# A change to a kernel

A Trainium2 kernel in raw Bass. Each change is traced through the code before it is run; then its result is given, and at the end why.

## The inputs

From the reference program:

~~~python
kernel_name = 'mk_adj_preln_d1_adj_r2_95023a'
_drawn_inputs = setup_inputs
def setup_inputs(seed: int=0):
    np.random.seed(seed)
    _w = jnp.asarray
    def _rec_inputs():
        import jax
        import jax.numpy as jnp
        _gk = jax.random.key(seed)
        x = -1.394e-06 + 0.9999 * jax.random.normal(jax.random.fold_in(_gk, 1), (4096, 256), jnp.float32)
        _a = jax.random.bernoulli(jax.random.fold_in(_gk, 2), 0.000976562, (4096, 4096))
        _a = jnp.logical_or(_a, jnp.swapaxes(_a, -1, -2))
        _a = jnp.logical_or(_a, jnp.eye(4096, dtype=bool))
        adj = _a
        return (x, adj)
    x, adj = _rec_inputs()
    def _L0_gnn_setup():
        import jax, jax.numpy as jnp
        import numpy as np
        import math
        N = 4096
        D_IN = 256
        LOCAL_D = 256
        GLOBAL_D = 256
        key = jax.random.key(seed)
        ks = jax.random.split(key, 16)
        s = 1.0 / math.sqrt(D_IN)
        adj = jax.random.bernoulli(ks[0], 0.01, (N, N))
        adj = adj | jnp.eye(N, dtype=bool)
        return {'adj_matrix': adj, 'x': jax.random.normal(ks[1], (N, D_IN), jnp.float32), 'masked_x': jax.random.normal(ks[2], (N, D_IN), jnp.float32), 'Wlq': jax.random.normal(ks[3], (D_IN, LOCAL_D), jnp.float32) * s, 'Wlk': jax.random.normal(ks[4], (D_IN, LOCAL_D), jnp.float32) * s, 'Wlv': jax.random.normal(ks[5], (D_IN, D_IN), jnp.float32) * s, 'blv': jax.random.normal(ks[6], (D_IN,), jnp.float32) * 0.01, 'Wgq': jax.random.normal(ks[7], (D_IN, GLOBAL_D), jnp.float32) * s, 'Wgk': jax.random.normal(ks[8], (D_IN, GLOBAL_D), jnp.float32) * s, 'Wgv': jax.random.normal(ks[9], (D_IN, D_IN), jnp.float32) * s, 'bgv': jax.random.normal(ks[10], (D_IN,), jnp.float32) * 0.01, 'Wes': jax.random.normal(ks[11], (D_IN, 1), jnp.float32) * s, 'Wev': jax.random.normal(ks[12], (D_IN, D_IN), jnp.float32) * s, 'bev': jax.random.normal(ks[13], (D_IN,), jnp.float32) * 0.01}
    _L0_gnn_all = _L0_gnn_setup()
    _L0_gnn_in = {k: v for k, v in _L0_gnn_all.items() if k in ('masked_x', 'Wlq', 'Wlk', 'Wlv', 'blv', 'Wgq', 'Wgk', 'Wgv', 'bgv', 'Wes', 'Wev', 'bev')}
    del _L0_gnn_all
    return {'x': x, 'adj': adj, 'L0_gnn_masked_x': _L0_gnn_in['masked_x'], 'L0_gnn_Wlq': _L0_gnn_in['Wlq'], 'L0_gnn_Wlk': _L0_gnn_in['Wlk'], 'L0_gnn_Wlv': _L0_gnn_in['Wlv'], 'L0_gnn_blv': _L0_gnn_in['blv'], 'L0_gnn_Wgq': _L0_gnn_in['Wgq'], 'L0_gnn_Wgk': _L0_gnn_in['Wgk'], 'L0_gnn_Wgv': _L0_gnn_in['Wgv'], 'L0_gnn_bgv': _L0_gnn_in['bgv'], 'L0_gnn_Wes': _L0_gnn_in['Wes'], 'L0_gnn_Wev': _L0_gnn_in['Wev'], 'L0_gnn_bev': _L0_gnn_in['bev']}
def setup_inputs(seed=0):
    import zlib
    import numpy as np
    out = dict(_drawn_inputs(seed))
    spreads = {}
    factors = {'L0_gnn_blv': 8.0,
     'L0_gnn_Wgq': 4.893,
     'L0_gnn_Wgk': 5.133,
     'L0_gnn_Wgv': 2.667,
     'L0_gnn_bgv': 8.0,
     'L0_gnn_bev': 64.0}
    for name, (base, spread) in spreads.items():
        noise = np.random.default_rng([zlib.crc32(name.encode()), seed]).standard_normal(out[name].shape)
        drawn = base * np.exp(spread * noise) if base else spread * noise
        out[name] = jnp.asarray(drawn.astype(out[name].dtype))
    for name, factor in factors.items():
        out[name] = (out[name] * factor).astype(out[name].dtype)
    return out
~~~

## The kernel

This version passes the check below. Parts that the changes do not touch are left out, as marked.

~~~python
from contextlib import ExitStack
import concourse.bass as bass
from concourse import mybir
P = 128
F32, F16, U8, I32 = mybir.dt.float32, mybir.dt.float16, mybir.dt.uint8, mybir.dt.int32
ALU, ACT = mybir.AluOpType, mybir.ActivationFunctionType
AX_X = mybir.AxisListType.X
BLOCK = 512
CPB = BLOCK // P
GROUP = 2 * BLOCK
CPG = GROUP // P
H_SCALE = 2.0 ** 10
Q_TOP = 2.0 ** 12
W_SCALE = 2.0 ** 14
V_SCALE = 2.0 ** 10
LN_P_SCALE = 10.397207708399179
EPS = 1e-5
MASKED = 1e9
TINY = 1e-18
def build(nc, x, adj, mxT, mx, WlqT, WlkT, Wlv, blv, WgqT, WgkT, Wgv, bgv, Wes, Wev, bev, out):
    N, D = x.shape
    T = N // P
    NB = N // BLOCK
    NG = N // GROUP
    DC = D // P
    NP = T // 2
    NPER = NP * NG
    PC = 12
    QH = 3
    LAG_E = 5
    LAG_V = 6
    NS = 5
    NPT = 3
    NBI = 3
    XG = 4
    LAST = 2 * NG * (NP - 1)
    END = LAST - 4
    SCALE = float(D) ** -0.5
# ... lines 39 to 44 left out
    with ExitStack() as ctx:
        def sb(name, shape, dt=F32):
            return ctx.enter_context(nc.sbuf_tensor(name, shape, dt))
        def psum(name, shape, dt=F32):
            return ctx.enter_context(nc.psum_tensor(name, shape, dt))
        def sem(name):
            return ctx.enter_context(nc.semaphore(name))
        ps_x = psum("ps_x", [P, 2, BLOCK])
        ps_v = psum("ps_v", [P, BLOCK])
        ps_w = psum("ps_w", [P, BLOCK])
        ps_u = psum("ps_u", [P, 2, 2 * D])
        ps_q = psum("ps_q", [P, 2, 2 * D])
# ... lines 57 to 62 left out
        hT = sb("hT", [P, T, 2 * DC, P], F16)
        hW = sb("hW", [P, NG, 3, 2, BLOCK], F16)
        v_rows = sb("v_rows", [P, T, 2 * D], F16)
        h_rows = v_rows
# ... lines 67 to 70 left out
        h32 = p_base[:, :].rearrange("p (g j d) -> p g j d", g=2, j=CPB)
# ... lines 72 to 75 left out
        bias = sb("bias", [P, NBI, 2, BLOCK])
# ... lines 77 to 95 left out
        q_hl = sb("q_hl", [P, 2, 7, P], F16)
        qT = sb("qT", [P, 2, 2 * 7, P], F16)
        xm = sb("xm", [P, 2, 2, D])
        wgv_sb = xm[:, 0]
        g_sb = xm[:, 1]
        t_sb = sb("t_sb", [P, 2, D])
        wlv_sb = t_sb[:, :]
        r_base = sb("r_base", [P, 2 * D])
        r12 = r_base[:, :].rearrange("p (t d) -> p t d", t=2)
# ... lines 105 to 118 left out
        ones32 = sb("ones32", [P, P])
        eps_sb = sb("eps_sb", [P, 1])
        xbarT = sb("xbarT", [P, DC])
        st6 = sb("st6", [P, XG, CPB, 6])
        mv = sb("mv", [P, XG, CPB, 2])
        sd = sb("sd", [P, XG, CPB])
        rs_h = sb("rs_h", [P, XG, CPB])
        nb_h = sb("nb_h", [P, XG, CPB])
# ... lines 127 to 131 left out
        rmax = sb("rmax", [P, 2])
        rclamp = sb("rclamp", [P, 2])
        rpow = sb("rpow", [P, 2])
        cq = sb("cq", [P, 2, 2])
# ... lines 136 to 163 left out
        s_x = [sem(f"s_x{i}") for i in range(XG)]
        s_hT = [sem(f"s_hT{i}") for i in range(NB)]
        s_qT = [sem(f"s_qT{i}") for i in range(2)]
# ... lines 167 to 175 left out
        s_const = sem("s_const")
        s_bn, s_mv, s_sd, s_rs, s_nb = (sem(n) for n in ("s_bn", "s_mv", "s_sd", "s_rs", "s_nb"))
        s_h, s_hhi, s_hlo = sem("s_h"), sem("s_hhi"), sem("s_hlo")
        s_x0_half, s_q0 = sem("s_x0_half"), sem("s_q0")
        s_mps, s_m = sem("s_mps"), sem("s_m")
        s_wtop, s_wsum, s_wcl, s_wscale, s_vunit, s_whi, s_wlo = (
            sem(n) for n in ("s_wtop", "s_wsum", "s_wcl", "s_wscale", "s_vunit", "s_whi", "s_wlo"))
# ... lines 183 to 185 left out
        s_q, s_rowscale, s_cq, s_invc, s_big, s_gsc = (
            sem(n) for n in ("s_q", "s_rowscale", "s_cq", "s_invc", "s_big", "s_gsc"))
        s_qf, s_qs, s_qhi, s_qlo = (sem(n) for n in ("s_qf", "s_qs", "s_qhi", "s_qlo"))
# ... lines 189 to 204 left out
        def plain(g, c, b, hl):
            return hT[:, (2 * g + b) * CPB:(2 * g + b + 1) * CPB, hl * DC + c, :]
        def mixed(g, f, hl):
            return hW[:, g, f, hl]
        A21, A22, A11, A12, S1, S2, S3, S4 = range(8)
        def ring(count, size):
            return 16 * (count // size + 1)
# ... lines 212 to 215 left out
        V_AT = {2: (0,), 3: (1, 2), 4: (3,), 5: (4, 5), 6: (6,), 7: (7, 8), 8: (9,), 9: tuple(range(10, 16))}
        BIAS_AT = {2: (0, 1), 3: (2,), 4: (3,), 5: (4,), 6: (5,), 7: (6,)}
        OUT_AT = {2: (0,), 3: (1,), 4: (2,), 5: (3,), 6: (4,)}
        X_AT = {1: (4, 5), 2: (6,), 3: (7,)}
        Q1_AT = 7
        HALVES = 3
        WARM = 9
        WARM_2 = 6
        VLAG = 1
        G_AT = 5
        G_COPY = 7
        V_G = max(n for n in range(sum(len(V_AT.get(b, ())) for b in range(G_AT + 1))) if n % 3 == 0)
        def rows_done(g):
            return g + 1 + min(g + 1, HALVES)
        def hT_full(k):
            return 32 if k < HALVES else 16
        def v_bank(n):
            return (ps_u[:, 1], ps_q[:, 1], ps_q[:, 0])[n % 3]
        def p_rows(u):
            if u < END:
                return p_hl[:, u % 2]
            k = (u - END) % 5
            return p_hl[:, k] if k < 2 else p_more[:, (2 * NPER - 3 + k - 2) % NBI]
# ... lines 239 to 242 left out
        def mx_home(n):
            return mx_homes[(n - QH) % 4]
        def scale_steps(n):
            return 3 * min(n, QH) + 5 * max(n - QH, 0)
        def t_rows(n):
            return end_rows[:, 0] if n == NP - 2 else t_sb[:, :, :]
        def turned(u):
            return (s_pT[u % NPT], ring(u, NPT)) if u < LAST else (s_pT_end[u - LAST], 16)
        @block.sync
        def _(sp):
            def load_x(g):
                if g >= XG:
                    sp.wait_ge(s_h, CPB * (g - XG + 1))
                    sp.wait_ge(s_bn, CPB * (g - XG + 1))
                if g == 0:
                    sp.dma_start(xg[:, 0, 0:2], x_groups[0][:, 0:2]).then_inc(s_x0_half, 16)
                    return
                sp.dma_start(xg[:, g % XG], x_groups[g]).then_inc(s_x[g % XG], 16)
            def transpose_h(g):
                if g < HALVES:
                    for i in range(2):
                        sp.wait_ge(s_hlo, 2 * g + i + 1)
                        k = g * CPB + 2 * i
                        sp.dma_start_transpose(hT[:, k:k + 2].rearrange("p k c q -> p (k c) q"),
                                               h_rows[:, k:k + 2].rearrange("p k d -> p (k d)")).then_inc(s_hT[g], 16)
                    return
                sp.wait_ge(s_hhi, rows_done(g))
                sp.wait_ge(s_hlo, rows_done(g))
                sp.dma_start_transpose(
                    hT[:, g * CPB:(g + 1) * CPB].rearrange("p k c q -> p (k c) q"),
                    h_rows[:, g * CPB:(g + 1) * CPB].rearrange("p k d -> p (k d)")).then_inc(s_hT[g], 16)
            def transpose_q(n):
                if n == 0:
                    sp.wait_ge(s_q0, 2)
                else:
                    sp.wait_ge(s_qlo, n)
                if n >= 2:
                    sp.wait_ge(s_p4, NG * (n - 1))
                    sp.wait_ge(s_p7, NG * (n - 1))
                if NG * n >= PC:
                    sp.dma_start_transpose(qT[:, n % 2], q_hl[:, :, :, :].rearrange("p a f d -> p (a f d)")
                                           ).then_inc(s_qT[n % 2], 16)
                else:
                    sp.dma_start_transpose(qT[:, n % 2, 0:8],
                                           q_hl[:, :, :, :].rearrange("p a f d -> p (a f d)")[:, 0:8 * P]
                                           ).then_inc(s_qT[n % 2], 16)
# ... lines 289 to 298 left out
            def load_adj(p):
                if p >= 2:
                    sp.wait_ge(s_bias, 2 * (p - 1))
                n, g = p // NG, p % NG
                sp.dma_start(adj8[:, p % 2], adj_pairs[n][:, :, g * GROUP:(g + 1) * GROUP]).then_inc(s_adj[p % 2], 16)
            def load_mxT_q(n):
                if n == 1:
                    sp.dma_start(mxT_f[:, :, :, :], mxT_pairs[n]).then_inc(s_mxq1, 16)
                    return
                if n >= 2:
                    sp.wait_ge(s_q, n)
                    sp.wait_ge(s_side, 1)
                sp.dma_start(mxT_q[:, :, :, :], mxT_pairs[n]).then_inc(s_mxq, 16)
# ... lines 312 to 333 left out
            def load_rows(n):
# ... lines 335 to 342 left out
                sp.dma_start(xm[:, 0], x_pairs[n]).then_inc(s_xm, 16)
                sp.dma_start(xm[:, 1], mx_pairs[n]).then_inc(s_xm, 16)
            def store(n):
                sp.wait_ge(s_fin, n + 1)
                sp.dma_start(out_pairs[n], t_rows(n)).then_inc(s_out, 16)
            def cols(w):
                return w.rearrange("(c p) d -> p c d", p=P)
            load_x(0)
            sp.dma_start(wq_t, cols(WlqT)).then_inc(s_wqk, 16)
            sp.dma_start(wk_t, cols(WlkT)).then_inc(s_wqk, 16)
            sp.dma_start(xg[:, 0, 2:4], x_groups[0][:, 2:4]).then_inc(s_x[0], 16)
            load_mxT_q(0)
            load_x(1)
            load_mxT_q(1)
            sp.dma_start(wlv_sb, cols(Wlv)).then_inc(s_wlv, 16)
            load_x(2)
            for g in range(NB):
                transpose_h(g)
                if g == 0:
                    transpose_q(0)
                    load_adj(0)
                    load_x(3)
                if g == 1:
                    load_adj(1)
                for k in X_AT.get(g, ()):
# ... lines 368 to 419 left out
        def _(pool):
            nc.gpsimd.memset(ones16[:, :], 1.0).then_inc(s_const, 1)
            nc.gpsimd.memset(ones32[:, :], 1.0).then_inc(s_const, 1)
            nc.gpsimd.memset(eps_sb[:, :], EPS / H_SCALE ** 2).then_inc(s_const, 1)
            def h_low(g):
                if g < HALVES:
                    for i in range(2):
                        pool.wait_ge(s_hhi, 2 * g + i + 1)
                        k = g * CPB + 2 * i
                        nc.gpsimd.tensor_tensor(h_rows[:, k:k + 2, D:2 * D], h32[:, g % 2, 2 * i:2 * i + 2],
                                                h_rows[:, k:k + 2, 0:D], ALU.subtract).then_inc(s_hlo, 1)
                    return
                pool.wait_ge(s_h, CPB * (g + 1))
                nc.gpsimd.tensor_copy(h_rows[:, g * CPB:(g + 1) * CPB, 0:D], h32[:, g % 2]).then_inc(s_hhi, 1)
                pool.wait_ge(s_hhi, rows_done(g))
                nc.gpsimd.tensor_tensor(h_rows[:, g * CPB:(g + 1) * CPB, D:2 * D], h32[:, g % 2],
                                        h_rows[:, g * CPB:(g + 1) * CPB, 0:D], ALU.subtract).then_inc(s_hlo, 1)
# ... lines 437 to 443 left out
            def split(src, hi, lo, done):
                pool.wait_ge(s_tw, step[0])
                nc.gpsimd.tensor_copy(hi, src).then_inc(s_tw, 1)
                step[0] += 1
                pool.wait_ge(s_tw, step[0])
                nc.gpsimd.tensor_tensor(lo, src, hi, ALU.subtract).then_inc(done, 1)
            def keys_t1(g):
                for b in (2 * g, 2 * g + 1):
                    pool.wait_ge(s_hT[b], hT_full(b))
                if g:
                    pool.wait_ge(s_t4, g)
                forms(twv[:, 0], plain(g, 0, 1, 0), plain(g, 0, 1, 1), ALU.add)
                forms(twv[:, 0], twv[:, 0], plain(g, 0, 0, 0), ALU.subtract)
# ... lines 457 to 545 left out
            pool.wait_ge(s_xm_end, 32)
            nc.gpsimd.tensor_tensor(edge_rows[:, 1], edge_rows[:, 1], edge_rows[:, 0], ALU.add).then_inc(s_rest_end, 1)
            pool.wait_ge(s_e_end, 2)
            nc.gpsimd.tensor_tensor(edge_rows[:, 0], end_rows[:, 3], edge_rows[:, 0], ALU.add).then_inc(s_rest_end, 1)
        @block.scalar
        def _(act):
            def h_deviation(g):
                b = g % XG
                act.wait_ge(s_mv, CPB * (g + 1))
                if g == 0:
                    act.wait_ge(s_const, 3)
                if g >= XG:
                    act.wait_ge(s_rs, g - XG + 1)
                nc.scalar.activation(sd[:, b], mv[:, b, :, 1], ACT.Sqrt, bias=eps_sb[:, 0:1],
                                     scale=1.0 / H_SCALE ** 2).then_inc(s_sd, 1)
            def h_apply(g):
                b = g % XG
                act.wait_ge(s_nb, g + 1)
                if g >= 2:
                    act.wait_ge(s_hlo, rows_done(g - 2))
                for j in range(CPB):
                    nc.scalar.activation(h32[:, g % 2, j], xg[:, b, j], ACT.Relu, bias=nb_h[:, b, j:j + 1],
                                         scale=rs_h[:, b, j:j + 1]).then_inc(s_h, 1)
                    if g < HALVES and j % 2:
                        h_high_half(g, j // 2)
            def h_high_half(g, i):
                act.wait_ge(s_h, CPB * g + 2 * i + 2)
                k = g * CPB + 2 * i
                nc.scalar.activation(h_rows[:, k:k + 2, 0:D], h32[:, g % 2, 2 * i:2 * i + 2], ACT.Copy
                                     ).then_inc(s_hhi, 1)
            def q_high_first():
                act.wait_ge(s_cq, 1)
                for t, at in ((0, A11), (1, A21)):
                    nc.scalar.activation(q4[:, 0, at:at + 2], ps_q[:, t, 0:D].rearrange("p (c d) -> p c d", c=DC),
                                         ACT.Copy, scale=cq[:, 0, t:t + 1]).then_inc(s_qf, 1)
            def q_keep():
                act.wait_ge(s_q, 2)
                nc.scalar.activation(f32q[:, 0:4].rearrange("p (t c) d -> p t c d", t=2)[:, ::-1],
                                     ps_u[:, 0].rearrange("p (t c d) -> p t c d", t=2, c=DC), ACT.Copy
                                     ).then_inc(s_qf, 1)
            def v_high(n):
                act.wait_ge(s_vp, n + 1)
# ... lines 588 to 590 left out
            def q_scale(n):
                act.wait_ge(s_cq, n + 1)
                act.wait_ge(s_gsc, n + 1)
                if n >= 2:
                    act.wait_ge(s_qlo, n - 1)
                for t, at in ((1, A21), (0, A11)):
                    rows = f32q[:, at:at + 2] if n == 1 else ps_q[:, t, 0:D].rearrange("p (c d) -> p c d", c=DC)
                    scale = cqs[:, t:t + 1] if n >= QH else cq[:, n % 2, t:t + 1]
                    nc.scalar.activation(f32q[:, at:at + 2], rows, ACT.Copy, scale=scale).then_inc(s_qf, 1)
            def weights_high():
                act.wait_ge(s_nscale, 1)
                act.wait_ge(s_gev, 5)
                nc.scalar.activation(m_hl[:, 0], mge[:, :, :], ACT.Copy, scale=nscale[:, 0:1]).then_inc(s_mwhi, 1)
            def wev_high():
                act.wait_ge(s_mwlo, 1)
                act.wait_ge(s_q, QH)
                nc.scalar.activation(wev_hl[:, 0], wev_sb[:, :, :], ACT.Copy, scale=nscale[:, 1:2]).then_inc(s_wvhi, 1)
            def mx_high(n):
                act.wait_ge(s_mscale, n - QH + 1)
                act.wait_ge(s_qT[(n - 1) % 2], ring(n - 1, 2))
                for t in range(2):
                    nc.scalar.activation(mx_rows[:, t], mx_rows[:, t], ACT.Copy, scale=mscale[:, t:t + 1]).then_inc(s_ms, 1)
                act.wait_ge(s_ms, 2 * (n - QH + 1))
                nc.scalar.activation(mx_hl[:, :, 0], mx_rows, ACT.Copy).then_inc(s_mhi, 1)
            def q_high(n):
                if n >= 1:
                    act.wait_ge(s_qT[(n - 1) % 2], ring(n - 1, 2))
                if NG * n >= PC:
                    act.wait_ge(s_qs, 4 * (n - PC // NG + 1))
                    nc.scalar.activation(q_hl[:, 0], f32q[:, 1:8], ACT.Copy).then_inc(s_qhi, 1)
                else:
                    act.wait_ge(s_qf, 2 * n + 3)
                    nc.scalar.activation(q4[:, 0], f32q[:, 0:4], ACT.Copy).then_inc(s_qhi, 1)
            q4 = q_hl[:, :, :, :].rearrange("p a f d -> p (a f d)")[:, 0:8 * P].rearrange("p (a f d) -> p a f d", a=2, d=P)
# ... lines 625 to 657 left out
            def p_high(u):
# ... lines 659 to 668 left out
                elif u >= 2:
                    act.wait_ge(*turned(u - 2))
                nc.scalar.activation(p_rows(u)[:, 0], s32[:, p % NS, t], ACT.Copy).then_inc(s_phi, 1)
            h_deviation(0)
            act.wait_ge(s_mps, 1)
            nc.scalar.activation(m_sb, ps_pro.rearrange("p (c d) -> p c d", c=DC), ACT.Copy,
                                 scale=SCALE).then_inc(s_m, 1)
            for g in range(NB):
                h_apply(g)
                if g + 1 < NB:
                    h_deviation(g + 1)
                if g == 0:
                    q_high_first()
                    q_keep()
                if g == 1:
                    act.wait_ge(s_wscale, 1)
                    nc.scalar.activation(w_hl[:, 0], wlv_sb, ACT.Copy, scale=w_scale[:, 0:1]).then_inc(s_whi, 1)
                if g == G_COPY:
                    act.wait_ge(s_mps, 2)
# ... lines 688 to 740 left out
        def _(pe):
# ... lines 742 to 750 left out
            def project(n, width):
                if n == 0:
                    pe.wait_ge(s_mxq, 16)
                elif n == 1:
                    pe.wait_ge(s_mxq1, 16)
                elif n == 2:
                    pe.wait_ge(s_mxq, 32)
                else:
                    pe.wait_ge(s_mT, 16 * (n - QH + 1))
                    if n == QH:
                        pe.wait_ge(s_mwlo, 1)
                if n >= 2:
                    pe.wait_ge(s_qf, 2 * n + 1)
                if n == 2:
                    pe.wait_ge(s_vlo, T // 2)
                    pe.wait_ge(s_gev, 4)
                if n >= 4:
                    pe.wait_ge(s_c2, 2 * (n - 3))
                if n >= QH:
                    split_product(n, m_hl, width).then_inc(s_q, 1)
                    return
                src = mxT_f if n == 1 else mxT_q
                for t in range(2):
                    for c in range(DC):
                        bank = ps_u[:, 0, t * D:(t + 1) * D] if n == 1 else ps_q[:, t, 0:width]
                        last = nc.tensor.matmul(bank, src[:, t, c], mge[:, c, 0:width], start=c == 0,
                                                stop=c == DC - 1)
                last.then_inc(s_q, 1)
            def side_scores():
                pe.wait_ge(s_gev, 4)
                pe.wait_ge(s_wgv, 32)
                for n, src in ((0, mxT_q), (1, mxT_f)):
# ... lines 783 to 787 left out
            def q_form(n, f, hl):
                if NG * n >= PC:
                    return qT[:, n % 2, hl * 7 + f - 1]
                return qT[:, n % 2, hl * 4 + f]
# ... lines 792 to 794 left out
                return nc.tensor.matmul(bank, q_form(n, f, 0), keys(0), start=False, stop=stop, skip_group_check=True)
            def classic(p, t, b):
                n, g = p // NG, p % NG
                if g == 0 and t == 0 and b == 0:
                    pe.wait_ge(s_qT[n % 2], ring(n, 2))
                if n == 0:
                    k = 2 * g + b
                    pe.wait_ge(s_hT[k], hT_full(k))
                bank, free, full = {(0, 0): (ps_w[:, :], s_o11, s_p2), (0, 1): (ps_v[:, :], s_o12, s_p3),
                                    (1, 0): (ps_x[:, 1], s_o21, s_p4), (1, 1): (ps_x[:, 0], s_o22, s_p7)}[t, b]
                if p >= 1:
                    pe.wait_ge(free, p)
                if p == 0 and t == 1 and b == 1:
                    pe.wait_ge(s_wcl, 1)
                half = (A21, A22) if t else (A11, A12)
                product(bank, n, g, half[0], lambda hl: plain(g, 0, b, hl), True, False)
                product(bank, n, g, half[1], lambda hl: plain(g, 1, b, hl), False, True).then_inc(full, 1)
            def p1(p):
                n, g = p // NG, p % NG
                if g == 0:
                    pe.wait_ge(s_qT[n % 2], ring(n, 2))
                if p == PC:
                    pe.wait_ge(s_o22, PC)
                elif p == PC + 1:
# ... lines 819 to 918 left out
            def v_product(n):
                if n == 0:
                    pe.wait_ge(s_wlo, 1)
                if n == V_G + 3:
                    pe.wait_ge(s_m, 2)
                if n >= 3:
                    pe.wait_ge(s_vlo, n - 2)
                k = n // 2
                pe.wait_ge(s_hT[k], hT_full(k))
                bank = v_bank(n)
                for j in range(2):
                    first = True
# ... lines 931 to 937 left out
            def mean_columns(g):
                pe.wait_ge(s_hhi, rows_done(g))
                pe.wait_ge(s_hlo, rows_done(g))
                if g == 0:
                    pe.wait_ge(s_qf, 3)
                for kc in range(g * CPB, (g + 1) * CPB):
                    for c in range(DC):
                        for hl in range(2):
                            at = hl * D + c * P
                            last = nc.tensor.matmul(ps_mean[:, c:c + 1], h_rows[:, kc, at:at + P], ones16[:, 0:1],
                                                    start=kc + c + hl == 0, stop=kc == T - 1 and hl == 1,
                                                    skip_group_check=True)
                if g == NB - 1:
                    last.then_inc(s_xbar, 1)
# ... lines 952 to 957 left out
            def keep_busy(count):
                for _ in range(count):
                    nc.tensor.matmul(ps_w[:, 0:P], ones32[:, :], ones32[:, :], start=True, stop=True)
            pe.wait_ge(s_const, 2)
            keep_busy(WARM)
            pe.wait_ge(s_wqk, 32)
            weight_product(wq_t, wk_t)
            for b in range(NB):
                if b == 0:
                    pe.wait_ge(s_m, 1)
                    project(0, D)
                    project(1, D)
                    pe.wait_ge(s_wtop, 1)
                    nc.tensor.matmul(ps_norm, ones32[:, :], w_top[:, :], start=True, stop=True).then_inc(s_wsum, 1)
                    mean_columns(0)
                    keep_busy(WARM_2)
                if b >= 1:
                    for t in range(2):
                        classic((b - 1) // 2, t, (b - 1) % 2)
                if b >= 2:
                    mean_columns(b - 1)
                for n in V_AT.get(b, ()):
# ... lines 980 to 1049 left out
                    project(n, D + 2)
        @block.vector
        def _(dve):
            def h_stats(g):
                b = g % XG
                if g:
                    dve.wait_ge(s_x[b], 16 * (g // XG + 1))
                for j in range(CPB):
                    if g == 0 and j == 0:
                        dve.wait_ge(s_x0_half, 16)
                    if g == 0 and j == 2:
                        dve.wait_ge(s_x[0], 16)
                    nc.vector.bn_stats(st6[:, b, j], xg[:, b, j]).then_inc(s_bn, 1)
                for j in range(CPB):
                    dve.wait_ge(s_bn, CPB * g + j + 1)
                    nc.vector.bn_aggr(mv[:, b, j], st6[:, b, j]).then_inc(s_mv, 1)
            def h_scales(g):
                b = g % XG
                dve.wait_ge(s_sd, g + 1)
                if g >= XG:
                    dve.wait_ge(s_h, CPB * (g - XG + 1))
                nc.vector.reciprocal(rs_h[:, b], sd[:, b]).then_inc(s_rs, 1)
                dve.wait_ge(s_rs, g + 1)
                dve.wait_ge(s_mv, CPB * (g + 1))
                nc.vector.scalar_tensor_tensor(nb_h[:, b], mv[:, b, :, 0], -1.0, rs_h[:, b], ALU.mult, ALU.mult
                                               ).then_inc(s_nb, 1)
            def q_rows(n):
                k = scale_steps(n)
                dve.wait_ge(s_q, n + 1)
                rows = ps_q[:, :, 0:D]
                if n == 1:
                    dve.wait_ge(s_qf, 3)
                    rows = f32q[:, 0:4].rearrange("p (t c) d -> p t (c d)", t=2)
                nc.vector.tensor_reduce(rmax[:, ::-1] if n == 1 else rmax[:, :], rows, AX_X, ALU.max,
                                        apply_absolute_value=True).then_inc(s_rowscale, 1)
                if n >= QH:
                    dve.wait_ge(s_mu, n - QH + 1)
# ... lines 1087 to 1292 left out
                    v_rows[:, 2 * n:2 * n + 2, D:2 * D], v_bank(n).rearrange("p (k d) -> p k d", k=2),
                    V_SCALE / (H_SCALE * W_SCALE), v_rows[:, 2 * n:2 * n + 2, 0:D], ALU.mult, ALU.subtract
                    ).then_inc(s_vlo, 1)
            def q_low_first(t):
                dve.wait_ge(s_qf, t + 1)
                at = (A11, A21)[t]
                nc.vector.scalar_tensor_tensor(
                    q4[:, 1, at:at + 2], ps_q[:, t, 0:D].rearrange("p (c d) -> p c d", c=DC), cq[:, 0, t:t + 1],
                    q4[:, 0, at:at + 2], ALU.mult, ALU.subtract).then_inc(s_q0, 1)
            q4 = q_hl[:, :, :, :].rearrange("p a f d -> p (a f d)")[:, 0:8 * P].rearrange("p (a f d) -> p a f d", a=2, d=P)
            def w_tops():
                dve.wait_ge(s_wlv, 16)
                nc.vector.tensor_reduce(w_top[:, :], wlv_sb.rearrange("p c d -> p (c d)"), AX_X, ALU.max,
                                        apply_absolute_value=True).then_inc(s_wtop, 1)
            def w_scales():
                dve.wait_ge(s_wsum, 1)
# ... lines 1309 to 1325 left out
                else:
                    out12(k // 2)
                    out22(k // 2)
            h_stats(0)
            h_scales(0)
            h_stats(1)
            q_rows(0)
            h_scales(1)
            q_low_first(0)
            q_low_first(1)
            w_tops()
            q_row_scales(0)
            h_stats(2)
            h_scales(2)
            w_scales()
            h_stats(3)
            h_scales(3)
            w_low()
# ... lines 1344 to 1500 left out
def kernel(x, adj, L0_gnn_masked_x, L0_gnn_Wlq, L0_gnn_Wlk, L0_gnn_Wlv, L0_gnn_blv, L0_gnn_Wgq, L0_gnn_Wgk,
# ... lines 1502 to 1506 left out
    N, D = mx.shape
# ... lines 1508 to 1526 left out
    args = [nc.dram_tensor(name, a.shape, mybir.dt.from_np(a.dtype), kind="ExternalInput").ap()
            for name, a in arrays.items()]
    args.append(nc.dram_tensor("out", (N, D), F32, kind="ExternalOutput").ap())
# ... lines 1530 to 1532 left out
~~~

## The check

Each version is built for the chip and then run in the instruction-level simulator with its race detector on. The run must end, and the outputs must be finite and agree with the reference within bounds. A version can fail by a data race, a semaphore race, a deadlock, NaN or inf, wrong values, a read of memory that it has not written, or a refusal by the build. The simulator fills memory that was never written with NaN and refuses most reads of bytes that still belong to an earlier tile.

## Change 1, to the kernel above

~~~diff
--- before.py
+++ after.py
@@ -98,6 +98,7 @@
         xm = sb("xm", [P, 2, 2, D])
         wgv_sb = xm[:, 0]
         g_sb = xm[:, 1]
+        ident = xm[:, 1, 0, 0:P]
         t_sb = sb("t_sb", [P, 2, D])
         wlv_sb = t_sb[:, :]
         r_base = sb("r_base", [P, 2 * D])
@@ -176,7 +177,8 @@
         s_const = sem("s_const")
         s_bn, s_mv, s_sd, s_rs, s_nb = (sem(n) for n in ("s_bn", "s_mv", "s_sd", "s_rs", "s_nb"))
         s_h, s_hhi, s_hlo = sem("s_h"), sem("s_hhi"), sem("s_hlo")
-        s_x0_half, s_q0 = sem("s_x0_half"), sem("s_q0")
+        s_x0_half, s_tr, s_thi, s_tlo = (sem(n) for n in ("s_x0_half", "s_tr", "s_thi", "s_tlo"))
+        s_qfirst, s_cq0, s_qtr, s_qthi, s_qtlo = (sem(n) for n in ("s_qfirst", "s_cq0", "s_qtr", "s_qthi", "s_qtlo"))
         s_mps, s_m = sem("s_mps"), sem("s_m")
         s_wtop, s_wsum, s_wcl, s_wscale, s_vunit, s_whi, s_wlo = (
             sem(n) for n in ("s_wtop", "s_wsum", "s_wcl", "s_wscale", "s_vunit", "s_whi", "s_wlo"))
@@ -219,6 +221,7 @@
         X_AT = {1: (4, 5), 2: (6,), 3: (7,)}
         Q1_AT = 7
         HALVES = 3
+        TP = 2
         WARM = 9
         WARM_2 = 6
         VLAG = 1
@@ -227,8 +230,21 @@
         V_G = max(n for n in range(sum(len(V_AT.get(b, ())) for b in range(G_AT + 1))) if n % 3 == 0)
         def rows_done(g):
             return g + 1 + min(g + 1, HALVES)
-        def hT_full(k):
-            return 32 if k < HALVES else 16
+        def keys_ready(k):
+            if k < TP:
+                return s_tlo, 2 * (k + 1)
+            return s_hT[k], 32 if k < HALVES else 16
+        def turn_bank(g, i):
+            return (ps_v[:, :], ps_w[:, :], ps_q[:, 0], ps_q[:, 1])[2 * g + i]
+        def turn_q_bank(t):
+            return (ps_u[:, 1, 0:D], ps_x[:, 1, 0:D])[t]
+        def turn_keys(g, i, hl):
+            k = g * CPB + 2 * i
+            return hT[:, k:k + 2, hl * DC:(hl + 1) * DC]
+        def q_ready(n):
+            return 16 * (n // 2 + n % 2)
+        def stat_step(g, i=0):
+            return i + 1 if g == 0 else g + 2
         def v_bank(n):
             return (ps_u[:, 1], ps_q[:, 1], ps_q[:, 0])[n % 3]
         def p_rows(u):
@@ -243,7 +259,7 @@
         def mx_home(n):
             return mx_homes[(n - QH) % 4]
         def scale_steps(n):
-            return 3 * min(n, QH) + 5 * max(n - QH, 0)
+            return 3 * min(n, 1) + 3 * min(n, QH) + 5 * max(n - QH, 0)
         def t_rows(n):
             return end_rows[:, 0] if n == NP - 2 else t_sb[:, :, :]
         def turned(u):
@@ -272,10 +288,7 @@
                     hT[:, g * CPB:(g + 1) * CPB].rearrange("p k c q -> p (k c) q"),
                     h_rows[:, g * CPB:(g + 1) * CPB].rearrange("p k d -> p (k d)")).then_inc(s_hT[g], 16)
             def transpose_q(n):
-                if n == 0:
-                    sp.wait_ge(s_q0, 2)
-                else:
-                    sp.wait_ge(s_qlo, n)
+                sp.wait_ge(s_qlo, n)
                 if n >= 2:
                     sp.wait_ge(s_p4, NG * (n - 1))
                     sp.wait_ge(s_p7, NG * (n - 1))
@@ -347,21 +360,20 @@
                 sp.dma_start(out_pairs[n], t_rows(n)).then_inc(s_out, 16)
             def cols(w):
                 return w.rearrange("(c p) d -> p c d", p=P)
-            load_x(0)
             sp.dma_start(wq_t, cols(WlqT)).then_inc(s_wqk, 16)
             sp.dma_start(wk_t, cols(WlkT)).then_inc(s_wqk, 16)
+            load_x(0)
             sp.dma_start(xg[:, 0, 2:4], x_groups[0][:, 2:4]).then_inc(s_x[0], 16)
             load_mxT_q(0)
             load_x(1)
             load_mxT_q(1)
             sp.dma_start(wlv_sb, cols(Wlv)).then_inc(s_wlv, 16)
             load_x(2)
+            load_x(3)
+            load_adj(0)
             for g in range(NB):
-                transpose_h(g)
-                if g == 0:
-                    transpose_q(0)
-                    load_adj(0)
-                    load_x(3)
+                if g >= TP:
+                    transpose_h(g)
                 if g == 1:
                     load_adj(1)
                 for k in X_AT.get(g, ()):
@@ -421,11 +433,18 @@
             nc.gpsimd.memset(ones16[:, :], 1.0).then_inc(s_const, 1)
             nc.gpsimd.memset(ones32[:, :], 1.0).then_inc(s_const, 1)
             nc.gpsimd.memset(eps_sb[:, :], EPS / H_SCALE ** 2).then_inc(s_const, 1)
+            pool.wait_ge(s_const, 2)
+            nc.gpsimd.affine_select(ident, ones32[:, :], pattern=[[-1, P]], compare_op=ALU.is_equal, fill=0.0, base=0,
+                                    channel_multiplier=1).then_inc(s_const, 1)
             def h_low(g):
                 if g < HALVES:
                     for i in range(2):
+                        pool.wait_ge(s_h, CPB * g + 2 * i + 2)
+                        if g == 0:
+                            pool.wait_ge(s_cq, 1)
+                        k = g * CPB + 2 * i
+                        nc.gpsimd.tensor_copy(h_rows[:, k:k + 2, 0:D], h32[:, g % 2, 2 * i:2 * i + 2]).then_inc(s_hhi, 1)
                         pool.wait_ge(s_hhi, 2 * g + i + 1)
-                        k = g * CPB + 2 * i
                         nc.gpsimd.tensor_tensor(h_rows[:, k:k + 2, D:2 * D], h32[:, g % 2, 2 * i:2 * i + 2],
                                                 h_rows[:, k:k + 2, 0:D], ALU.subtract).then_inc(s_hlo, 1)
                     return
@@ -449,7 +468,7 @@
                 nc.gpsimd.tensor_tensor(lo, src, hi, ALU.subtract).then_inc(done, 1)
             def keys_t1(g):
                 for b in (2 * g, 2 * g + 1):
-                    pool.wait_ge(s_hT[b], hT_full(b))
+                    pool.wait_ge(*keys_ready(b))
                 if g:
                     pool.wait_ge(s_t4, g)
                 forms(twv[:, 0], plain(g, 0, 1, 0), plain(g, 0, 1, 1), ALU.add)
@@ -549,38 +568,43 @@
             nc.gpsimd.tensor_tensor(edge_rows[:, 0], end_rows[:, 3], edge_rows[:, 0], ALU.add).then_inc(s_rest_end, 1)
         @block.scalar
         def _(act):
-            def h_deviation(g):
+            def h_deviation(g, i=0):
                 b = g % XG
-                act.wait_ge(s_mv, CPB * (g + 1))
-                if g == 0:
+                tiles = slice(2 * i, 2 * i + 2) if g == 0 else slice(0, CPB)
+                act.wait_ge(s_mv, CPB * g + tiles.stop)
+                if g == 0 and i == 0:
                     act.wait_ge(s_const, 3)
                 if g >= XG:
-                    act.wait_ge(s_rs, g - XG + 1)
-                nc.scalar.activation(sd[:, b], mv[:, b, :, 1], ACT.Sqrt, bias=eps_sb[:, 0:1],
+                    act.wait_ge(s_rs, stat_step(g - XG, 1))
+                nc.scalar.activation(sd[:, b, tiles], mv[:, b, tiles, 1], ACT.Sqrt, bias=eps_sb[:, 0:1],
                                      scale=1.0 / H_SCALE ** 2).then_inc(s_sd, 1)
-            def h_apply(g):
+            def h_apply(g, i=0):
                 b = g % XG
-                act.wait_ge(s_nb, g + 1)
+                act.wait_ge(s_nb, stat_step(g, i))
                 if g >= 2:
                     act.wait_ge(s_hlo, rows_done(g - 2))
-                for j in range(CPB):
+                if 2 <= g < TP + 2:
+                    act.wait_ge(s_tr, 2 * (g - 1))
+                for j in range(2 * i, 2 * i + 2) if g == 0 else range(CPB):
                     nc.scalar.activation(h32[:, g % 2, j], xg[:, b, j], ACT.Relu, bias=nb_h[:, b, j:j + 1],
                                          scale=rs_h[:, b, j:j + 1]).then_inc(s_h, 1)
-                    if g < HALVES and j % 2:
-                        h_high_half(g, j // 2)
-            def h_high_half(g, i):
-                act.wait_ge(s_h, CPB * g + 2 * i + 2)
-                k = g * CPB + 2 * i
-                nc.scalar.activation(h_rows[:, k:k + 2, 0:D], h32[:, g % 2, 2 * i:2 * i + 2], ACT.Copy
-                                     ).then_inc(s_hhi, 1)
-            def q_high_first():
-                act.wait_ge(s_cq, 1)
-                for t, at in ((0, A11), (1, A21)):
-                    nc.scalar.activation(q4[:, 0, at:at + 2], ps_q[:, t, 0:D].rearrange("p (c d) -> p c d", c=DC),
-                                         ACT.Copy, scale=cq[:, 0, t:t + 1]).then_inc(s_qf, 1)
+            def turn_high(g, i):
+                act.wait_ge(s_tr, 2 * g + i + 1)
+                nc.scalar.activation(turn_keys(g, i, 0), turn_bank(g, i).rearrange("p (k c q) -> p k c q", k=2, c=DC), ACT.Copy
+                                     ).then_inc(s_thi, 1)
+            def q_first(t):
+                act.wait_ge(*((s_cq, 1) if t else (s_cq0, 1)))
+                at = (A11, A21)[t]
+                nc.scalar.activation(f32q[:, at:at + 2], ps_q[:, t, 0:D].rearrange("p (c d) -> p c d", c=DC), ACT.Copy,
+                                     scale=cq[:, 0, t:t + 1]).then_inc(s_qf, 1)
+            def q_turn_high(t):
+                act.wait_ge(s_qtr, t + 1)
+                at = (A11, A21)[t]
+                nc.scalar.activation(qT[:, 0, at:at + 2], turn_q_bank(t).rearrange("p (c q) -> p c q", c=DC),
+                                     ACT.Copy).then_inc(s_qthi, 1)
             def q_keep():
                 act.wait_ge(s_q, 2)
-                nc.scalar.activation(f32q[:, 0:4].rearrange("p (t c) d -> p t c d", t=2)[:, ::-1],
+                nc.scalar.activation(f32q[:, 4:8].rearrange("p (t c) d -> p t c d", t=2)[:, ::-1],
                                      ps_u[:, 0].rearrange("p (t c d) -> p t c d", t=2, c=DC), ACT.Copy
                                      ).then_inc(s_qf, 1)
             def v_high(n):
@@ -594,7 +618,7 @@
                 if n >= 2:
                     act.wait_ge(s_qlo, n - 1)
                 for t, at in ((1, A21), (0, A11)):
-                    rows = f32q[:, at:at + 2] if n == 1 else ps_q[:, t, 0:D].rearrange("p (c d) -> p c d", c=DC)
+                    rows = f32q[:, 4 + at:6 + at] if n == 1 else ps_q[:, t, 0:D].rearrange("p (c d) -> p c d", c=DC)
                     scale = cqs[:, t:t + 1] if n >= QH else cq[:, n % 2, t:t + 1]
                     nc.scalar.activation(f32q[:, at:at + 2], rows, ACT.Copy, scale=scale).then_inc(s_qf, 1)
             def weights_high():
@@ -607,14 +631,14 @@
                 nc.scalar.activation(wev_hl[:, 0], wev_sb[:, :, :], ACT.Copy, scale=nscale[:, 1:2]).then_inc(s_wvhi, 1)
             def mx_high(n):
                 act.wait_ge(s_mscale, n - QH + 1)
-                act.wait_ge(s_qT[(n - 1) % 2], ring(n - 1, 2))
+                act.wait_ge(s_qT[(n - 1) % 2], q_ready(n - 1))
                 for t in range(2):
                     nc.scalar.activation(mx_rows[:, t], mx_rows[:, t], ACT.Copy, scale=mscale[:, t:t + 1]).then_inc(s_ms, 1)
                 act.wait_ge(s_ms, 2 * (n - QH + 1))
                 nc.scalar.activation(mx_hl[:, :, 0], mx_rows, ACT.Copy).then_inc(s_mhi, 1)
             def q_high(n):
-                if n >= 1:
-                    act.wait_ge(s_qT[(n - 1) % 2], ring(n - 1, 2))
+                if n >= 2:
+                    act.wait_ge(s_qT[(n - 1) % 2], q_ready(n - 1))
                 if NG * n >= PC:
                     act.wait_ge(s_qs, 4 * (n - PC // NG + 1))
                     nc.scalar.activation(q_hl[:, 0], f32q[:, 1:8], ACT.Copy).then_inc(s_qhi, 1)
@@ -669,18 +693,28 @@
                 elif u >= 2:
                     act.wait_ge(*turned(u - 2))
                 nc.scalar.activation(p_rows(u)[:, 0], s32[:, p % NS, t], ACT.Copy).then_inc(s_phi, 1)
-            h_deviation(0)
+            h_deviation(0, 0)
+            h_apply(0, 0)
             act.wait_ge(s_mps, 1)
             nc.scalar.activation(m_sb, ps_pro.rearrange("p (c d) -> p c d", c=DC), ACT.Copy,
                                  scale=SCALE).then_inc(s_m, 1)
-            for g in range(NB):
+            h_deviation(0, 1)
+            turn_high(0, 0)
+            h_apply(0, 1)
+            q_first(0)
+            turn_high(0, 1)
+            q_first(1)
+            q_turn_high(0)
+            h_deviation(1)
+            q_turn_high(1)
+            for g in range(1, NB):
                 h_apply(g)
                 if g + 1 < NB:
                     h_deviation(g + 1)
-                if g == 0:
-                    q_high_first()
+                if g == 1:
                     q_keep()
-                if g == 1:
+                    turn_high(1, 0)
+                    turn_high(1, 1)
                     act.wait_ge(s_wscale, 1)
                     nc.scalar.activation(w_hl[:, 0], wlv_sb, ACT.Copy, scale=w_scale[:, 0:1]).then_inc(s_whi, 1)
                 if g == G_COPY:
@@ -775,7 +809,24 @@
                         bank = ps_u[:, 0, t * D:(t + 1) * D] if n == 1 else ps_q[:, t, 0:width]
                         last = nc.tensor.matmul(bank, src[:, t, c], mge[:, c, 0:width], start=c == 0,
                                                 stop=c == DC - 1)
+                    if n == 0 and t == 0:
+                        last.then_inc(s_qfirst, 1)
                 last.then_inc(s_q, 1)
+            def turn_half(g, i):
+                pe.wait_ge(s_h, CPB * g + 2 * i + 2)
+                bank = turn_bank(g, i)
+                for j in range(2):
+                    for c in range(DC):
+                        last = nc.tensor.matmul(bank[:, (j * DC + c) * P:(j * DC + c + 1) * P],
+                                                h32[:, g % 2, 2 * i + j, c * P:(c + 1) * P], ident, start=True, stop=True)
+                last.then_inc(s_tr, 1)
+            def turn_q(t):
+                pe.wait_ge(s_qf, t + 1)
+                at = (A11, A21)[t]
+                for c in range(DC):
+                    last = nc.tensor.matmul(turn_q_bank(t)[:, c * P:(c + 1) * P], f32q[:, at + c], ident, start=True,
+                                            stop=True)
+                last.then_inc(s_qtr, 1)
             def side_scores():
                 pe.wait_ge(s_gev, 4)
                 pe.wait_ge(s_wgv, 32)
@@ -795,11 +846,13 @@
                 return nc.tensor.matmul(bank, q_form(n, f, 0), keys(0), start=False, stop=stop, skip_group_check=True)
             def classic(p, t, b):
                 n, g = p // NG, p % NG
-                if g == 0 and t == 0 and b == 0:
-                    pe.wait_ge(s_qT[n % 2], ring(n, 2))
+                if p == 0 and b == 0:
+                    pe.wait_ge(s_qtlo, t + 1)
+                elif g == 0 and t == 0 and b == 0:
+                    pe.wait_ge(s_qT[n % 2], q_ready(n))
                 if n == 0:
                     k = 2 * g + b
-                    pe.wait_ge(s_hT[k], hT_full(k))
+                    pe.wait_ge(*keys_ready(k))
                 bank, free, full = {(0, 0): (ps_w[:, :], s_o11, s_p2), (0, 1): (ps_v[:, :], s_o12, s_p3),
                                     (1, 0): (ps_x[:, 1], s_o21, s_p4), (1, 1): (ps_x[:, 0], s_o22, s_p7)}[t, b]
                 if p >= 1:
@@ -812,7 +865,7 @@
             def p1(p):
                 n, g = p // NG, p % NG
                 if g == 0:
-                    pe.wait_ge(s_qT[n % 2], ring(n, 2))
+                    pe.wait_ge(s_qT[n % 2], q_ready(n))
                 if p == PC:
                     pe.wait_ge(s_o22, PC)
                 elif p == PC + 1:
@@ -924,7 +977,7 @@
                 if n >= 3:
                     pe.wait_ge(s_vlo, n - 2)
                 k = n // 2
-                pe.wait_ge(s_hT[k], hT_full(k))
+                pe.wait_ge(*keys_ready(k))
                 bank = v_bank(n)
                 for j in range(2):
                     first = True
@@ -962,18 +1015,23 @@
             keep_busy(WARM)
             pe.wait_ge(s_wqk, 32)
             weight_product(wq_t, wk_t)
-            for b in range(NB):
-                if b == 0:
-                    pe.wait_ge(s_m, 1)
-                    project(0, D)
-                    project(1, D)
+            pe.wait_ge(s_const, 4)
+            turn_half(0, 0)
+            pe.wait_ge(s_m, 1)
+            project(0, D)
+            turn_half(0, 1)
+            turn_q(0)
+            turn_q(1)
+            project(1, D)
+            for b in range(1, NB):
+                for t in range(2):
+                    classic((b - 1) // 2, t, (b - 1) % 2)
+                if b == 1:
+                    turn_half(1, 0)
+                    turn_half(1, 1)
                     pe.wait_ge(s_wtop, 1)
                     nc.tensor.matmul(ps_norm, ones32[:, :], w_top[:, :], start=True, stop=True).then_inc(s_wsum, 1)
                     mean_columns(0)
-                    keep_busy(WARM_2)
-                if b >= 1:
-                    for t in range(2):
-                        classic((b - 1) // 2, t, (b - 1) % 2)
                 if b >= 2:
                     mean_columns(b - 1)
                 for n in V_AT.get(b, ()):
@@ -1050,36 +1108,59 @@
                     project(n, D + 2)
         @block.vector
         def _(dve):
-            def h_stats(g):
+            def h_stats(g, i=0):
                 b = g % XG
-                if g:
+                tiles = range(2 * i, 2 * i + 2) if g == 0 else range(CPB)
+                if g == 0 and i == 0:
+                    dve.wait_ge(s_x0_half, 16)
+                else:
                     dve.wait_ge(s_x[b], 16 * (g // XG + 1))
-                for j in range(CPB):
-                    if g == 0 and j == 0:
-                        dve.wait_ge(s_x0_half, 16)
-                    if g == 0 and j == 2:
-                        dve.wait_ge(s_x[0], 16)
+                for j in tiles:
                     nc.vector.bn_stats(st6[:, b, j], xg[:, b, j]).then_inc(s_bn, 1)
-                for j in range(CPB):
+                for j in tiles:
                     dve.wait_ge(s_bn, CPB * g + j + 1)
                     nc.vector.bn_aggr(mv[:, b, j], st6[:, b, j]).then_inc(s_mv, 1)
-            def h_scales(g):
+            def h_scales(g, i=0):
                 b = g % XG
-                dve.wait_ge(s_sd, g + 1)
+                tiles = slice(2 * i, 2 * i + 2) if g == 0 else slice(0, CPB)
+                dve.wait_ge(s_sd, stat_step(g, i))
                 if g >= XG:
                     dve.wait_ge(s_h, CPB * (g - XG + 1))
-                nc.vector.reciprocal(rs_h[:, b], sd[:, b]).then_inc(s_rs, 1)
-                dve.wait_ge(s_rs, g + 1)
-                dve.wait_ge(s_mv, CPB * (g + 1))
-                nc.vector.scalar_tensor_tensor(nb_h[:, b], mv[:, b, :, 0], -1.0, rs_h[:, b], ALU.mult, ALU.mult
-                                               ).then_inc(s_nb, 1)
+                nc.vector.reciprocal(rs_h[:, b, tiles], sd[:, b, tiles]).then_inc(s_rs, 1)
+                dve.wait_ge(s_rs, stat_step(g, i))
+                dve.wait_ge(s_mv, CPB * g + tiles.stop)
+                nc.vector.scalar_tensor_tensor(nb_h[:, b, tiles], mv[:, b, tiles, 0], -1.0, rs_h[:, b, tiles], ALU.mult,
+                                               ALU.mult).then_inc(s_nb, 1)
+            def turn_low(g, i):
+                dve.wait_ge(s_thi, 2 * g + i + 1)
+                nc.vector.tensor_tensor(turn_keys(g, i, 1), turn_bank(g, i).rearrange("p (k c q) -> p k c q", k=2, c=DC),
+                                        turn_keys(g, i, 0), ALU.subtract).then_inc(s_tlo, 1)
+            def q_first(t):
+                dve.wait_ge(*((s_q, 1) if t else (s_qfirst, 1)))
+                nc.vector.tensor_reduce(rmax[:, t:t + 1], ps_q[:, t, 0:D], AX_X, ALU.max, apply_absolute_value=True
+                                        ).then_inc(s_rowscale, 1)
+                dve.wait_ge(s_rowscale, 3 * t + 1)
+                nc.vector.tensor_scalar(rclamp[:, t:t + 1], rmax[:, t:t + 1], TINY, 2.0 / Q_TOP, ALU.max, ALU.mult
+                                        ).then_inc(s_rowscale, 1)
+                dve.wait_ge(s_rowscale, 3 * t + 2)
+                nc.vector.tensor_scalar(cq[:, 0, t:t + 1].bitcast(I32), rclamp[:, t:t + 1].bitcast(I32), 0x7F800000, 0x7F800000,
+                                        ALU.bitwise_and, ALU.bitwise_xor).then_inc(s_cq if t else s_cq0, 1)
+                nc.vector.tensor_scalar(rpow[:, t:t + 1].bitcast(I32), rclamp[:, t:t + 1].bitcast(I32), 0x7F800000, None,
+                                        ALU.bitwise_and).then_inc(s_rowscale, 1)
+                if t:
+                    dve.sem_inc(s_gsc, 1)
+            def q_turn_low(t):
+                dve.wait_ge(s_qthi, t + 1)
+                at = (A11, A21)[t]
+                nc.vector.tensor_tensor(qT[:, 0, 4 + at:6 + at], turn_q_bank(t).rearrange("p (c q) -> p c q", c=DC),
+                                        qT[:, 0, at:at + 2], ALU.subtract).then_inc(s_qtlo, 1)
             def q_rows(n):
                 k = scale_steps(n)
                 dve.wait_ge(s_q, n + 1)
                 rows = ps_q[:, :, 0:D]
                 if n == 1:
                     dve.wait_ge(s_qf, 3)
-                    rows = f32q[:, 0:4].rearrange("p (t c) d -> p t (c d)", t=2)
+                    rows = f32q[:, 4:8].rearrange("p (t c) d -> p t (c d)", t=2)
                 nc.vector.tensor_reduce(rmax[:, ::-1] if n == 1 else rmax[:, :], rows, AX_X, ALU.max,
                                         apply_absolute_value=True).then_inc(s_rowscale, 1)
                 if n >= QH:
@@ -1293,13 +1374,6 @@
                     v_rows[:, 2 * n:2 * n + 2, D:2 * D], v_bank(n).rearrange("p (k d) -> p k d", k=2),
                     V_SCALE / (H_SCALE * W_SCALE), v_rows[:, 2 * n:2 * n + 2, 0:D], ALU.mult, ALU.subtract
                     ).then_inc(s_vlo, 1)
-            def q_low_first(t):
-                dve.wait_ge(s_qf, t + 1)
-                at = (A11, A21)[t]
-                nc.vector.scalar_tensor_tensor(
-                    q4[:, 1, at:at + 2], ps_q[:, t, 0:D].rearrange("p (c d) -> p c d", c=DC), cq[:, 0, t:t + 1],
-                    q4[:, 0, at:at + 2], ALU.mult, ALU.subtract).then_inc(s_q0, 1)
-            q4 = q_hl[:, :, :, :].rearrange("p a f d -> p (a f d)")[:, 0:8 * P].rearrange("p (a f d) -> p a f d", a=2, d=P)
             def w_tops():
                 dve.wait_ge(s_wlv, 16)
                 nc.vector.tensor_reduce(w_top[:, :], wlv_sb.rearrange("p c d -> p (c d)"), AX_X, ALU.max,
@@ -1326,17 +1400,24 @@
                 else:
                     out12(k // 2)
                     out22(k // 2)
-            h_stats(0)
-            h_scales(0)
+            h_stats(0, 0)
+            h_scales(0, 0)
+            h_stats(0, 1)
+            h_scales(0, 1)
+            turn_low(0, 0)
+            q_first(0)
+            q_first(1)
             h_stats(1)
-            q_rows(0)
+            turn_low(0, 1)
+            q_turn_low(0)
+            q_turn_low(1)
             h_scales(1)
-            q_low_first(0)
-            q_low_first(1)
             w_tops()
             q_row_scales(0)
             h_stats(2)
+            turn_low(1, 0)
             h_scales(2)
+            turn_low(1, 1)
             w_scales()
             h_stats(3)
             h_scales(3)
~~~

### Trace

1. The hunks, in order.
- `ident` names 128 floats of `xm[:, 1]`, inside `g_sb`.
- Semaphores: `s_q0` goes; `s_tr`, `s_thi`, `s_tlo`, `s_qfirst`, `s_cq0`, `s_qtr`, `s_qthi`, `s_qtlo` come.
- `TP = 2`; `keys_ready` replaces `hT_full`; `turn_bank` uses ps_v, ps_w, ps_q[0], ps_q[1]; `turn_q_bank` uses ps_u[1] and ps_x[1]; `q_ready`, `stat_step`; `scale_steps` grows by 3 for n >= 1.
- Sync: no DMA transpose for groups 0 and 1 or for q 0; `load_x(3)` and `load_adj(0)` move forward.
- Pool: an `affine_select` into `ident`; it makes the high halves of `h_rows`.
- Scalar: group 0 statistics in halves; `turn_high`, `q_first`, `q_turn_high`; `q_keep` moves to f32q[4:8].
- Tensor: `turn_half`, `turn_q`, a new prologue, the norm product moved, WARM_2 dropped.
- Vector: halves, `turn_low`, `q_first`, `q_turn_low`, a new order.

2. `ident`. Memsets raise `s_const` to 3. Pool waits for 2 before reading `ones32`, the second memset. The select keeps 1.0 where p - j = 0 and fills 0.0 elsewhere: an identity. Its increment makes 4, and PE has `pe.wait_ge(s_const, 4)` before `turn_half(0, 0)`. Scalar's wait for 3 still covers `eps_sb`. Could the global weight product land on `ident` too early? The copy at `G_COPY` = 7 waits `s_mps` 2, raised by PE after `turn_half(1, 1)` at b = 1, and the last reader is on PE. The alias lines for `wq_t` and `wk_t` are left out.

3. Transpose arithmetic. `turn_half` computes lhsT.T @ ident with lhsT = h32[rows, 128 columns], so out[column, row]. Four slices of 128 fp32 fill one 2 KiB bank. Each has `start=True`; the Trainium skill's PSUM page says this clears bits, not data, and nothing accumulates on them, so the earlier slices stay. The rearrangement "(k c q)" matches (j*DC+c)*P, and hT[:, k:k+2, hl*2:hl*2+2] is what `plain` reads: hl*DC + c.

4. Statistics. `s_mv` waits: (0,0) 2, (0,1) 4, g=1 8. `s_sd`, `s_rs` and `s_nb` count 1, 2, 3, 4 for (0,0), (0,1), 1, 2; `stat_step` gives i+1, then g+2: 3 for g=1, 9 for g=7. `h_deviation(4)` waits `s_rs` 2, both halves of slot 0. `s_x[0]` is 16 after the second half and 32 after `load_x(4)`, as waited for.

5. h32 reuse. `h_apply(2)` overwrites slot 0: it waits `s_hlo` 2 and `s_tr` 2. `h_apply(3)` waits `s_hlo` rows_done(1) = 4 and `s_tr` 4. From g=4 there is no PE reader of that sort. Pool waits `s_h` 2, 4, 6... before each high copy, then `s_hhi` before subtracting. Does a `v_rows` write destroy `h_rows` early? `v_product(0)` comes at b=2, after `mean_columns(0)` and `(1)`, which wait `s_hhi` and `s_hlo`; `v_high(0)` waits `s_vp`. That order holds.

6. Banks. ps_v: turned half (0,0), read by Scalar then Vector (`s_thi` 1), rewritten by `classic(0, 0, 1)` after `s_tlo` 4. ps_w: half (0,1), rewritten by `classic(0, 0, 0)` after `s_tlo` 2. ps_q: `turn_half(1, *)` overwrites project(0); Scalar's reads gave `s_qf` 1 and 2, on which `turn_q` waited, and Vector's reduces precede them through cq. `v_product(1)` then takes ps_q[1] at b=3; PE has seen `s_tlo` 4 at b=2. ps_x[1]: `classic(0, 1, 0)` waits `s_qtlo` 2. ps_u[1]: `v_product(0)` comes after `s_qtlo` 1.
The lines that place `ps_pro`, `ps_norm` and `ps_mean` are left out. Visible waits are consistent: `s_m` 1 is waited before `project(0)`, hence before `turn_q(0)`; the mean waits `s_qf` 3, which is still `q_keep`; `s_wcl` still guards ps_x[0]. `turn_half(0, 0)` does run before `s_m` 1, so it would collide if `ps_pro` were ps_v. The wait `n == V_G + 3` for `s_m` 2, with n a multiple of 3, points instead at ps_u[1].

7. Query scales. Project(0) raises `s_qfirst` on the last t=0 matmul and `s_q` on the last of t=1. Vector reduces ps_q[0] while PE writes ps_q[1]: separate banks. `s_rowscale` per t: reduce, clamp, rpow. t=0 waits 1, 2; after rpow 3; t=1 waits 4, 5; total 6. `scale_steps(1)` = 6, (2) = 9, (3) = 12, agreeing. `s_cq` reaches 1 only for t=1. The exponent trick: v = rmax/2048 gives a power of two with rmax*cq in [4096, 8192), finite in fp16. `dve.sem_inc(s_gsc, 1)` keeps q_scale's count n+1; the part of `q_rows` that increments it, and `q_row_scales`, are left out. For the latter, rpow is followed by many Vector steps with completion waits.

8. q operands. `qT[:, 0, at:at+2]` is high and `4+at` is low, matching `q_form`'s hl*4+f. PE waits `s_qtlo` t+1 for p=0, b=0. `q_ready`: n=1 gives 16, n=2 gives 16, n=3 gives 32, n=4 gives 32; with n=0 removed from s_qT[0] these are exact. `q_high(1)` loses its wait, and no transpose has read q_hl yet. `s_qf`: 2 + 1 + 2 = 5 = 2*1+3. `q_keep` writes f32q[4:8] and q_scale(1) writes f32q[0:4]; PE's read of the latter finished at `s_qtr` 2, which Scalar waited on. `q_high` reads f32q[:, 1:8], so indices 4 to 7 exist.

9. Deadlock walk. Vector: stats and scales 0,0, then 0,1 (Scalar applies 0,0, needs `s_mps` 1, deviates 0,1). `turn_low(0, 0)` needs `s_thi` 1, which needs PE half (0,0), `s_h` 2. PE: `s_m`, project 0, half (0,1) on `s_h` 4, `turn_q` on `s_qf`. Scalar: `q_first(0)` on `s_cq0`, `turn_high(0, 1)`, `q_first(1)`, `q_turn_high(0)`, then `h_deviation(1)`, for which Vector's `h_stats(1)` is ahead of its own waits. `h_scales(1)` has `s_sd` 3 available. Scalar g=1: apply, `h_deviation(2)` on `s_mv` 12, issued before `turn_low(1, 0)`; q_keep; `turn_high(1, *)` on PE's halves after two classics. PE then waits `s_wtop`, already issued, and Vector's `w_scales` gets `s_wsum`. Pool's `s_cq` wait precedes the mean's need. No cycle.

10. Early loads. `load_adj(0)` and `load_x(3)` lose the ordering they had behind the transposes. If adj8 or xg[3] shared bytes with early weights there would be a race; the definitions are left out, and printed lines show no such sharing. At g=1, `load_x(4)` and `(5)` still wait `s_h` 4 and 8. Semaphore growth is seven; the total cannot be formed.

11. Weighing. No printed line yields a race, a missed count or a wrong layout. The riskiest new access is the turned key banks with their reuse by classic and v products; `pe.wait_ge(*keys_ready(k))` and the `s_qtlo` wait close it. The remaining risk is unseen aliasing with the earlier loads or `ident`, which would be a data race. The forecast is a pass.

Verdict before the run: it passes the check (chance of passing: 77 in 100).

### Result

The version passed the check.

## Why change 1 passed

A near version failed with a data race:

~~~text
PsumBankConflict: PSUM bank conflict (core 0): PE WRITE(ps_u) and the earlier Activation READ(ps_u) both use PSUM bank 5, partitions 0-31, and nothing orders them: the earlier instruction is Activation instruction #12 and engine PE is only synchronized with Activation instructions through #11.
Prior Instruction I-1515 : ACT Activation wait:S[s_qtr]>=1 out=[dt.float16@qT_set+256:[[3584, 128], [1, 256]]] in=[dt.float32@ps_u_set+768:[[1024, 128], [1, 256]], 0, 1, 0] func=ActivationFunctionType.Copy  update:S[s_qthi]++1
[cut]
~~~

From that version to this one:

~~~diff
--- before.py
+++ after.py
@@ -237,4 +237,6 @@
         def turn_bank(g, i):
             return (ps_v[:, :], ps_w[:, :], ps_q[:, 0], ps_q[:, 1])[2 * g + i]
+        def turn_q_bank(t):
+            return (ps_u[:, 1, 0:D], ps_x[:, 1, 0:D])[t]
         def turn_keys(g, i, hl):
             k = g * CPB + 2 * i
@@ -599,5 +601,5 @@
                 act.wait_ge(s_qtr, t + 1)
                 at = (A11, A21)[t]
-                nc.scalar.activation(qT[:, 0, at:at + 2], ps_u[:, 1, at * P:(at + 2) * P].rearrange("p (c q) -> p c q", c=DC),
+                nc.scalar.activation(qT[:, 0, at:at + 2], turn_q_bank(t).rearrange("p (c q) -> p c q", c=DC),
                                      ACT.Copy).then_inc(s_qthi, 1)
             def q_keep():
@@ -823,5 +825,5 @@
                 at = (A11, A21)[t]
                 for c in range(DC):
-                    last = nc.tensor.matmul(ps_u[:, 1, (at + c) * P:(at + c + 1) * P], f32q[:, at + c], ident, start=True,
+                    last = nc.tensor.matmul(turn_q_bank(t)[:, c * P:(c + 1) * P], f32q[:, at + c], ident, start=True,
                                             stop=True)
                 last.then_inc(s_qtr, 1)
@@ -1146,8 +1148,10 @@
                 nc.vector.tensor_scalar(rpow[:, t:t + 1].bitcast(I32), rclamp[:, t:t + 1].bitcast(I32), 0x7F800000, None,
                                         ALU.bitwise_and).then_inc(s_rowscale, 1)
+                if t:
+                    dve.sem_inc(s_gsc, 1)
             def q_turn_low(t):
                 dve.wait_ge(s_qthi, t + 1)
                 at = (A11, A21)[t]
-                nc.vector.tensor_tensor(qT[:, 0, 4 + at:6 + at], ps_u[:, 1, at * P:(at + 2) * P].rearrange("p (c q) -> p c q", c=DC),
+                nc.vector.tensor_tensor(qT[:, 0, 4 + at:6 + at], turn_q_bank(t).rearrange("p (c q) -> p c q", c=DC),
                                         qT[:, 0, at:at + 2], ALU.subtract).then_inc(s_qtlo, 1)
             def q_rows(n):
~~~

The easiest place to break is the turned query, where PE, Scalar and Vector share PSUM and the second half does not wait for all that Scalar and Vector do with the first. PE issues `turn_q(0)` then `turn_q(1)`; the second waits only `pe.wait_ge(s_qf, t + 1)`, that is `s_qf` 2. That covers Scalar's `q_first(1)`, but not `q_turn_high(0)`, which Scalar issues after it, nor Vector's `q_turn_low(0)`.

In the near version both halves lay in `ps_u[:, 1]`, at `at * P`. The message shows it: I-1515 waits `s_qtr` >= 1, reads `ps_u` and raises `s_qthi`; it is Activation #12, while PE is synchronized only through #11. The PE instruction is not named; it is likely the t=1 matmul of `turn_q`. Different columns do not help: by the PSUM skill page, and by the message, the conflict is per bank and 32-partition quadrant.

Here `return (ps_u[:, 1, 0:D], ps_x[:, 1, 0:D])[t]` gives each half its own bank. The next users wait: `classic(0, 1, 0)` on `s_qtlo` 2 for `ps_x[:, 1]`, and `v_product(0)` follows it for `ps_u[:, 1]`. The near version also lacked `dve.sem_inc(s_gsc, 1)`, while `q_scale(1)` waits `s_gsc` 2; what that omission would do was not run.

On a chip. No chip run of this version is shown, and a pass in the simulator leaves that open.

The trace in hindsight. The forecast was right. Steps 6 and 8 decided it, with their checks of the later users of `ps_u[:, 1]` and `ps_x[:, 1]`; that `turn_q(1)` runs beside the reads of half 0, the near version's fault, was never asked. Step 10 is right in "At g=1, `load_x(4)` and `(5)` still wait `s_h` 4 and 8", but leaves out that `load_x` also waits `s_bn` 4 and 8. Steps 2, 6, 7 and 10 leaned on left-out lines (`wq_t` aliases, the places of `ps_pro`, `ps_norm`, `ps_mean`, `s_gsc`, adj8). The pass settles those doubts for the simulator only.

To carry over. When two matmul groups are evacuated by other engines and the second group does not wait for the first's readers, check that they lie in different PSUM banks or different 32-partition quadrants, since disjoint columns of one bank and quadrant still conflict.
